# A change to a kernel

A Trainium2 kernel in raw Bass. Each change is traced through the code before it is run; then its result is given, and at the end why.

## The inputs

From the reference program:

~~~python
kernel_name = 'mk_gnn_ffn_d1_gnn_r8_a689a7'
~~~

The reference program's inputs, by name, type and shape:

~~~text
x: float32 [6250, 256]
src: int32 [100000]
dst: int32 [100000]
edge_attr_64: float32 [100000, 64]
edge_weight: float32 [100000]
L0_gnn_Wq: float32 [256, 256]
L0_gnn_bq: float32 [256]
L0_gnn_Wk: float32 [256, 256]
L0_gnn_bk: float32 [256]
L0_gnn_Wv: float32 [256, 256]
L0_gnn_bv: float32 [256]
L0_gnn_We: float32 [64, 32]
L0_gnn_be: float32 [32]
L0_gnn_Wo: float32 [256, 256]
L0_gnn_bo: float32 [256]
L0_gnn_ln1_g: float32 [256]
L0_gnn_ln1_b: float32 [256]
L0_gnn_ln2_g: float32 [256]
L0_gnn_ln2_b: float32 [256]
L0_gnn_W1: float32 [256, 1024]
L0_gnn_b1: float32 [1024]
L0_gnn_W2: float32 [1024, 256]
L0_gnn_b2: float32 [256]
L0_gnn_alpha: float32 [1]
L0_gnn_beta: float32 [1]
L0_ffn_Wg: float32 [256, 8]
L0_ffn_bg: float32 [8]
L0_ffn_W1: float32 [8, 256, 512]
L0_ffn_b1: float32 [8, 512]
L0_ffn_W2: float32 [8, 512, 256]
L0_ffn_b2: float32 [8, 256]
~~~

## The kernel

This version passes the check below. Parts that the changes do not touch are left out, as marked.

~~~python
import concourse.bass as bass
from concourse import mybir
from contextlib import ExitStack
fp32 = mybir.dt.float32
bf16 = mybir.dt.bfloat16
i32 = mybir.dt.int32
u32 = mybir.dt.uint32
ALU = mybir.AluOpType
ACT = mybir.ActivationFunctionType
AX = mybir.AxisListType
P = 128
NODES, D, HEADS, DH = 6250, 256, 8, 32
# ... lines 13 to 17 left out
WINDOWS = 50
EDGE_TILES = (EDGES + P - 1) // P
GROUP = 16
STEPS = (EDGE_TILES + WINDOWS - 1 + GROUP - 1) // GROUP * GROUP
SCOLS = (STEPS + P - 1) // P
STEPS_UP = SCOLS * P
TABLE_WINDOWS = STEPS - EDGE_TILES + 1
CHUNKS = 16
CHUNK_STEPS = STEPS // CHUNKS
CHUNK = CHUNK_STEPS * P
ACC = D + HEADS
TOKEN_WINDOWS = (NODES + P - 1) // P
PAIRS = (2 * TOKEN_WINDOWS * P + EXPERTS * (2 * P - 1)) // (2 * P)
BIG = 1e30
TINY = 1e-30
def bcast(ap, shape):
    return ap.broadcast_to(shape)
class Tools:
    def __init__(self, nc, ctx):
        self.nc, self.ctx = nc, ctx
    def sb(self, name, shape, dt=fp32):
        return self.ctx.enter_context(self.nc.sbuf_tensor(name, shape, dt))
    def ps(self, name, shape, dt=fp32):
        return self.ctx.enter_context(self.nc.psum_tensor(name, shape, dt))
    def sem(self, name):
        return self.ctx.enter_context(self.nc.semaphore(name))
def setup_phase(nc, g, a):
    with ExitStack() as ctx:
        t = Tools(nc, ctx)
        last_i = t.sb("last_i", [P, EDGE_TILES], i32)
# ... lines 48 to 66 left out
        loaded, consts, chain = t.sem("su_loaded"), t.sem("su_consts"), t.sem("su_chain")
        gathered, rows_out, rows_in = t.sem("su_gathered"), t.sem("su_rows_out"), t.sem("su_rows_in")
        tiles_known, laid, turned, evac = t.sem("su_tiles"), t.sem("su_laid"), t.sem("su_turned"), t.sem("su_evac")
        keys_out, x_in, stats = t.sem("su_keys_out"), t.sem("su_x_in"), t.sem("su_stats")
        block = ctx.enter_context(nc.Block())
        @block.sync
        def _(sp):
            sp.dma_start(last_i[:], bcast(a.last_dst, [P, EDGE_TILES])).then_inc(loaded, 16)
            sp.dma_start(g.xs, a.x.rearrange("(w p) d -> p w d", p=P)).then_inc(x_in, 16)
            sp.wait_ge(tiles_known, 1)
            with nc.allow_non_contiguous_dma(reason="two rows of 896 numbers"):
                sp.dma_start(a.steps_d[0:1, :].rearrange("o (c p) -> p (o c)", p=P), tile_i[:]).then_inc(rows_out, 16)
                sp.dma_start(a.steps_d[1:2, :].rearrange("o (c p) -> p (o c)", p=P), win_i[:]).then_inc(rows_out, 16)
            sp.wait_ge(rows_out, 32)
            sp.dma_start(g.tile_row[:], a.steps_d[0:1, :]).then_inc(rows_in, 16)
            sp.dma_start(g.win_row[0:1, LEAD:], a.steps_d[1:2, :]).then_inc(rows_in, 16)
            sp.wait_ge(laid, 1)
            sp.dma_start(a.keys_d[0:1, 1:1 + STEPS_UP * P].rearrange("o (c p e) -> p (o c) e", p=P, e=P),
                         key_g[:]).then_inc(keys_out, 16)
            sp.dma_start(a.keys_d[0:1, 0:1], pad[:]).then_inc(keys_out, 16)
            sp.wait_ge(keys_out, 32)
            sp.wait_ge(rows_in, 32)
        @block.gpsimd
        def _(pool):
            nc.gpsimd.iota(iota_tile[:], [[1, EDGE_TILES]], base=0, channel_multiplier=0,
                           allow_small_or_imprecise_dtypes=True).then_inc(consts, 1)
            nc.gpsimd.iota(iota_step[:], [[P, SCOLS]], base=0, channel_multiplier=1,
                           allow_small_or_imprecise_dtypes=True).then_inc(consts, 1)
            nc.gpsimd.iota(iota_p[:], [[0, 1]], base=0, channel_multiplier=1,
                           allow_small_or_imprecise_dtypes=True).then_inc(consts, 1)
            nc.gpsimd.iota(g.iota_row[:], [[1, P]], base=0, channel_multiplier=0,
                           allow_small_or_imprecise_dtypes=True).then_inc(consts, 1)
            nc.gpsimd.memset(pad[:], -5.0).then_inc(consts, 1)
            nc.gpsimd.memset(g.ones[:], 1.0).then_inc(consts, 1)
            nc.gpsimd.memset(g.win_row[0:1, 0:LEAD], 0).then_inc(consts, 1)
            pool.wait_ge(tiles_known, 1)
            for c in range(SCOLS):
                for into, rows in ((ends_g, a.ends_rows), (ew_g, a.ew_rows)):
                    nc.gpsimd.indirect_dma_start(
                        out=into[:, c, :], out_offset=None, in_=rows,
                        in_offset=bass.IndirectOffsetOnAxis(ap=tile_i[:, c:c + 1], axis=0)).then_inc(gathered, 16)
        @block.vector
        def _(dve):
# ... lines 110 to 114 left out
            dve.wait_ge(consts, 7)
# ... lines 116 to 133 left out
            dve.wait_ge(stats, WINDOWS)
# ... lines 135 to 141 left out
            for c in range(SCOLS):
                dve.wait_ge(turned, 3 * (c + 1))
# ... lines 144 to 149 left out
        def _(pe):
            pe.wait_ge(laid, 1)
            for c in range(SCOLS):
                if c >= 2:
                    pe.wait_ge(evac, c - 1)
                for n, rows in enumerate((rel_g, srcf_g, ew_g)):
                    nc.tensor.transpose(tp[c % 2][:, n * P:(n + 1) * P], rows[:, c, :], g.ident[:]).then_inc(turned, 1)
# ... lines 157 to 169 left out
def node_phase(nc, g, a):
    HALF = WINDOWS // 2
    with ExitStack() as ctx:
# ... lines 173 to 186 left out
        w_in, chain = t.sem("na_w_in"), t.sem("na_chain")
# ... lines 188 to 190 left out
        qkv_ready, q32_ready, zeroed = t.sem("na_qkv"), t.sem("na_q32"), t.sem("na_zeroed")
        hi_ready, rest_ready, mid_ready = t.sem("na_hi"), t.sem("na_rest"), t.sem("na_mid")
        kv_out = [t.sem("na_kv_out0"), t.sem("na_kv_out1")]
        block = ctx.enter_context(nc.Block())
# ... lines 195 to 197 left out
        def _(sp):
            with nc.allow_non_contiguous_dma(reason="two short vectors"):
                sp.dma_start(g1[:], a.ln1_g.rearrange("o (c p) -> p (o c)", p=P)).then_inc(w_in, 16)
                sp.dma_start(b1[:], a.ln1_b.rearrange("o (c p) -> p (o c)", p=P)).then_inc(w_in, 16)
            sp.dma_start(wqkv[:], a.wqkv.rearrange("(c p) n -> p c n", p=P)).then_inc(w_in, 16)
            sp.dma_start(bqkv[:], bcast(a.bqkv, [P, 3 * D])).then_inc(w_in, 16)
            sp.dma_start(be[:], bcast(a.be, [P, DH])).then_inc(w_in, 16)
            with sp.Fori(0, HALF) as i:
                for u in range(2):
                    w = i * 2 + u
                    sp.wait_ge(qkv_taken, w + 3)
                    sp.dma_start(k_w[bass.ds(w, 1), :, :].rearrange("o p d -> (o p) d"),
                                 kv[:, u, 0:D]).then_inc(kv_out[u], 16)
                    sp.dma_start(v_w[bass.ds(w, 1), :, :].rearrange("o p d -> (o p) d"),
                                 kv[:, u, D:2 * D]).then_inc(kv_out[u], 16)
            for u in range(2):
                sp.wait_ge(kv_out[u], 32 * HALF + 32)
        @block.gpsimd
        def _(pool):
            for part in g.q:
                nc.gpsimd.memset(part[:, WINDOWS:, :], 0.0).then_inc(zeroed, 1)
            pool.sem_inc(q_split, 2)
            with pool.Fori(0, HALF) as i:
                for u in range(2):
                    w = i * 2 + u
                    hi, mid, lo = (part[:, bass.ds(w, 1), :].rearrange("p o d -> p (o d)") for part in g.q)
                    pool.wait_ge(hi_ready, w + 1)
                    nc.gpsimd.tensor_tensor(rest[:, u, :], q32[:, u, :], hi, ALU.subtract).then_inc(rest_ready, 1)
                    pool.wait_ge(mid_ready, w + 1)
                    nc.gpsimd.tensor_tensor(lo, rest[:, u, :], mid, ALU.subtract).then_inc(q_split, 1)
            pool.wait_ge(zeroed, 3)
        @block.vector
        def _(dve):
# ... lines 231 to 243 left out
            dve.wait_ge(stats, WINDOWS)
# ... lines 245 to 311 left out
        def _(pe):
# ... lines 313 to 331 left out
            pe.sem_inc(xn_turned, 2)
            pe.sem_inc(qkv_ready, 2)
            pe.wait_ge(w_in, 80)
# ... lines 335 to 338 left out
UNIT = 4
UNITS = STEPS // UNIT
BODY = 4
TRIPS = UNITS // BODY
LEAD = UNIT
def gather_rows(nc, pool, table, rows, rows_in, staged, stage, carried):
    with pool.Fori(0, TRIPS) as i:
        for p in range(BODY):
            pool.wait_ge(staged, i * BODY + p + 1)
            pool.sem_inc(carried, 1)
            for s in range(UNIT):
                nc.gpsimd.indirect_dma_start(
                    out=rows[:, p, s, 0:D], out_offset=None, in_=table,
                    in_offset=bass.IndirectOffsetOnAxis(ap=stage[:, p, s:s + 1], axis=0)).then_inc(rows_in[p], 16)
def rows_landed(eng, rows_in, i, p):
    eng.wait_ge(rows_in[p], i * (16 * UNIT) + 16 * UNIT)
def values_of(nc, row, engine, first, count, most):
    _, values = nc.values_load_multi_w_load_instructions(
        row[0:1, bass.ds(first, count)], engines=[engine], min_val=0, max_val=most,
        skip_runtime_bounds_check_because="each row is worked out on the chip within these bounds, whatever the data is")
    return values
def score_phase(nc, g, a):
    with ExitStack() as ctx:
        t = Tools(nc, ctx)
        k = t.sb("k_rows", [P, BODY, UNIT, D])
        stage = t.sb("k_stage", [P, BODY, UNIT], i32)
# ... lines 365 to 373 left out
        k_free, ef_free, turned = t.sem("sc_k_free"), t.sem("sc_ef_free"), t.sem("sc_turned")
# ... lines 375 to 377 left out
        staged, selected, w_in = t.sem("sc_staged"), t.sem("sc_selected"), t.sem("sc_w_in")
        block = ctx.enter_context(nc.Block())
        ef_t = a.ef_t.rearrange("(t d) e -> t d e", d=ED)
        def load_edges(eng, name, n, p, first):
            eng.wait_ge(ef_free, n + 1)
# ... lines 383 to 387 left out
        def _(sp):
            sp.dma_start(we[:], a.We).then_inc(w_in, 16)
            with sp.Fori(0, TRIPS) as i:
                for p in range(BODY):
                    load_edges(sp, mybir.EngineType.SP, i * BODY + p, p, 0)
            for c in range(CHUNKS):
                sp.dma_start(g.gap[c * HEADS:(c + 1) * HEADS, :],
                             bcast(a.keys_d[0:1, c * CHUNK:c * CHUNK + CHUNK + 1], [HEADS, CHUNK + 1])).then_inc(keys_in, 16)
            sp.wait_ge(keys_in, 16 * CHUNKS)
        @block.gpsimd
        def _(pool):
            gather_rows(nc, pool, a.k_d, k, k_in, staged, stage, g.carried)
        @block.vector
        def _(dve):
# ... lines 402 to 405 left out
            dve.sem_inc(k_free, BODY)
            dve.sem_inc(ep_used, 2)
            dve.sem_inc(q_used, 2)
            def add_edges(i, n, slot):
                rows = k[:, slot % BODY, :, :].rearrange("p s (h d) -> p s h d", d=DH)
# ... lines 411 to 413 left out
                nc.vector.tensor_tensor(rows, rows, bcast(ep, [P, UNIT, HEADS, DH]), ALU.add).then_inc(ep_used, 1)
# ... lines 415 to 419 left out
            def select_ahead(n, slot):
                dve.wait_ge(turned, n + BODY)
                select(n + 3, slot + 3)
            def sum_heads(n, slot):
                dve.wait_ge(q_used, n + 3)
                nc.vector.tensor_reduce(out=g.scores[:, bass.ds(n * UNIT, UNIT), :],
                                        in_=k[:, slot % BODY, :, :].rearrange("p s (h d) -> p s h d", d=DH),
                                        op=ALU.add, axis=AX.X).then_inc(k_free, 1)
# ... lines 428 to 446 left out
        def _(act):
            def copy_turned(n, slot):
                act.wait_ge(turned, n + 1 + BODY)
# ... lines 450 to 452 left out
            def stage_rows(n, slot):
                act.wait_ge(k_free, n + 1)
                nc.scalar.copy(stage[:, slot % BODY, :], g.src[:, bass.ds(n * UNIT, UNIT)]).then_inc(staged, 1)
# ... lines 456 to 462 left out
            act.sem_inc(turn_copied, 2)
# ... lines 464 to 471 left out
        def _(pe):
            def turn(n, slot):
# ... lines 474 to 477 left out
                last.then_inc(turned, 1)
# ... lines 479 to 502 left out
            pe.sem_inc(ef_free, BODY)
            pe.sem_inc(turned, BODY)
            pe.sem_inc(onehotT_used, 2)
            pe.wait_ge(w_in, 16)
            turn(0, 0)
            project(0, 0, 0)
            with pe.Fori(0, TRIPS - 1) as i:
                trip(i, False)
            trip(TRIPS - 1, True)
def softmax_phase(nc, g, a):
    with ExitStack() as ctx:
        t = Tools(nc, ctx)
        sT = t.sb("sT", [P, CHUNK_STEPS, P])
        fwd = g.r1[:, 0:CHUNK]
        bwd = g.r1[:, CHUNK:2 * CHUNK]
        ends = t.sb("ends", [P, 4])
        row = t.sb("row", [1, 2, P])
        enter = t.sb("enter", [1, HEADS, CHUNKS])
# ... lines 521 to 527 stand in the diff
        gap_ready, chain = t.sem("mx_gap"), t.sem("mx_chain")
        weighted, turned, taken = t.sem("mx_weighted"), t.sem("mx_turned"), t.sem("mx_taken")
        ends_ready, row_ready, shift_ready, carry_ready = (t.sem("mx_ends"), t.sem("mx_row"),
                                                           t.sem("mx_shift"), t.sem("mx_carry"))
        max_ready, exp_ready, back, back_taken = t.sem("mx_max"), t.sem("mx_exp"), t.sem("mx_back"), t.sem("mx_back_t")
        block = ctx.enter_context(nc.Block())
        sT_flat = sT[:, :, :].rearrange("p j e -> p (j e)")
        gap = g.gap
        by_chunk = g.scores[:, :, :].rearrange("p (c j) h -> p c j h", j=CHUNK_STEPS)
        in_turn = g.r1[:, 0:CHUNK].rearrange("p (j c h) -> p j c h", c=CHUNKS, h=HEADS)
# ... lines 538 to 549 stand in the diff
            count = [0]
            def link(ins):
                count[0] += 1
                ins.then_inc(chain, 1)
                dve.wait_ge(chain, count[0])
            ew = g.ew[:, 0:STEPS].rearrange("p (c j) -> p c j", j=CHUNK_STEPS)[:, :, :, None]
            for c in range(CHUNKS):
                nc.vector.tensor_tensor(in_turn[:, :, c, :], by_chunk[:, c, :, :],
                                        bcast(ew[:, c, :, :], [P, CHUNK_STEPS, HEADS]), ALU.mult).then_inc(weighted, 1)
            link(nc.vector.tensor_tensor(bwd[:], gap[:, 1:], gap[:, 0:CHUNK], ALU.not_equal))
            link(nc.vector.tensor_scalar(gap[:, 0:CHUNK], bwd[:], -BIG, None, ALU.mult))
            for b in range(BATCHES):
                dve.wait_ge(turned, b + 1)
                nc.vector.tensor_copy(sT_flat[:, b * 512:(b + 1) * 512], tps[b % 2][:]).then_inc(taken, 1)
            dve.wait_ge(taken, BATCHES)
            def sweep(turn, gaps, data, out, last, step):
                def way(ap):
                    return ap[:, ::step] if step < 0 else ap
                link(nc.vector.tensor_tensor_scan(way(out), way(gaps), way(data), -BIG, ALU.add, ALU.max))
                link(nc.vector.tensor_copy(ends[:, 0:1], out[:, last:last + 1]))
                nc.vector.tensor_reduce(out=ends[:, 1:2], in_=gaps, op=ALU.min, axis=AX.X).then_inc(ends_ready, 1)
# ... lines 571 to 601 left out
        def _(act):
            act.wait_ge(ends_ready, 1)
            act.dma_start(gap[0:P - HEADS, CHUNK:CHUNK + 1], gap[HEADS:P, 0:1]).then_inc(gap_ready, 16)
            for b in range(BATCHES):
                if b == 0:
                    act.wait_ge(max_ready, 1)
                nc.scalar.activation(sT_flat[:, b * 512:(b + 1) * 512], sT_flat[:, b * 512:(b + 1) * 512],
                                     ACT.Exp).then_inc(exp_ready, 1)
        @block.tensor
        def _(pe):
            pe.wait_ge(weighted, CHUNKS)
            for b in range(BATCHES):
# ... lines 614 to 617 left out
                last.then_inc(turned, 1)
# ... lines 619 to 632 left out
def gather_phase(nc, g, a):
    with ExitStack() as ctx:
        t = Tools(nc, ctx)
        v = t.sb("v_rows", [P, BODY, UNIT, ACC])
        stage = t.sb("v_stage", [P, BODY, UNIT], i32)
# ... lines 638 to 640 left out
        staged, selected, weighted = t.sem("ag_staged"), t.sem("ag_selected"), t.sem("ag_weighted")
        zeroed, exp_in = t.sem("ag_zeroed"), t.sem("ag_exp_in")
        PARTS = UNIT - 1
        HALF_UNIT = UNIT // 2
        summed, added, part_added = t.sem("ag_summed"), t.sem("ag_added"), t.sem("ag_part")
        block = ctx.enter_context(nc.Block())
        @block.gpsimd
        def _(pool):
            gather_rows(nc, pool, a.v_d, v, v_in, staged, stage, g.carried)
        @block.scalar
        def _(act):
            with act.Fori(0, TRIPS) as i:
                for p in range(BODY):
                    n = i * BODY + p
                    act.wait_ge(summed, n + 2)
                    nc.scalar.copy(stage[:, p, :], g.src[:, bass.ds(n * UNIT, UNIT)]).then_inc(staged, 1)
                    nc.scalar.copy(v[:, p, :, D:ACC], g.scores[:, bass.ds(n * UNIT, UNIT), :]).then_inc(exp_in, 1)
        @block.vector
        def _(dve):
# ... lines 660 to 663 left out
            def weigh(n, p, half):
                steps = slice(half * HALF_UNIT, (half + 1) * HALF_UNIT)
                rows = v[:, p, steps, 0:D].rearrange("p s (h d) -> p s h d", d=DH)
                ex = g.scores[:, bass.ds(n * UNIT + half * HALF_UNIT, HALF_UNIT), :][:, :, :, None]
                nc.vector.tensor_tensor(rows, rows, bcast(ex, [P, HALF_UNIT, HEADS, DH]), ALU.mult).then_inc(weighted, 1)
            def add(n, slot, s, win):
                into = g.acc[:, bass.ds(win, 1), :].rearrange("p o c -> p (o c)")
                if s:
                    dve.wait_ge(part_added, n * PARTS + 4 * PARTS + s)
                else:
                    dve.wait_ge(added, n + 2)
                return nc.vector.tensor_tensor(into, into, sum_ps[slot % 2][s][:, 0:ACC],
                                               ALU.add).then_inc(added if s == PARTS else part_added, 1)
            nc.vector.memset(g.acc[:], 0.0).then_inc(zeroed, 1)
            for s in range(UNIT):
                nc.vector.memset(sum_ps[1][s][:, 0:ACC], 0.0).then_inc(zeroed, 1)
            dve.sem_inc(added, 1)
            dve.sem_inc(selected, 2)
            dve.sem_inc(part_added, 3 * PARTS)
            dve.wait_ge(zeroed, 1 + UNIT)
# ... lines 684 to 703 left out
            dve.wait_ge(added, UNITS + 2)
        @block.tensor
        def _(pe):
            pe.sem_inc(summed, 1 + BODY)
            with pe.Fori(0, TRIPS) as i:
                for p in range(BODY):
                    n = i * BODY + p
                    pe.wait_ge(selected, n + 3)
                    pe.wait_ge(exp_in, n + 1)
                    pe.wait_ge(added, n + 1)
                    for s in range(UNIT):
                        if s % HALF_UNIT == 0:
                            pe.wait_ge(weighted, n * 2 + s // HALF_UNIT + 1)
                        last = nc.tensor.matmul(sum_ps[p % 2][s][:, 0:ACC], onehot[:, p % 2, s, :], v[:, p, s, :],
                                                start=True, stop=True)
                    last.then_inc(summed, 1)
def attention_out_phase(nc, g, a):
    PAIRS_W = WINDOWS // 2
    with ExitStack() as ctx:
# ... lines 723 to 732 left out
        w_in, x_in = t.sem("ao_w_in"), [t.sem("ao_x_in0"), t.sem("ao_x_in1")]
        chain, attn_ready, turned, attnT_ready = t.sem("ao_chain"), t.sem("ao_attn"), t.sem("ao_turned"), t.sem("ao_attnT")
# ... lines 735 to 737 left out
        block = ctx.enter_context(nc.Block())
# ... lines 739 to 747 left out
        def _(sp):
            def load(n, u, i, more):
                sp.wait_ge(h0_ready, n + 1)
                sp.dma_start(xs[:, u, :, :], x_w[:, bass.ds(n * 2, 2), :]).then_inc(x_in[u], 16)
            sp.dma_start(wo[:], a.Wo.rearrange("(c p) n -> p c n", p=P)).then_inc(w_in, 16)
            sp.dma_start(bo[:, 0, :], a.bo).then_inc(w_in, 16)
            sp.dma_start(alpha[:], bcast(a.alpha, [P, 1])).then_inc(w_in, 16)
            sp.sem_inc(h0_ready, 2)
            w1, w2, b1, b2, beta, gain, bias = g.ffn_weights
            sp.dma_start(w1[:], a.W1.rearrange("(c p) n -> p c n", p=P)).then_inc(ffn_in, 16)
            sp.dma_start(w2[:], a.W2.rearrange("(c p) n -> p c n", p=P)).then_inc(ffn_in, 16)
            with nc.allow_non_contiguous_dma(reason="short vectors"):
                for into, vector in ((b1, a.b1), (gain, a.ln2_g), (bias, a.ln2_b)):
                    sp.dma_start(into[:], vector.rearrange("o (c p) -> p (o c)", p=P)).then_inc(ffn_in, 16)
            sp.dma_start(b2[:], bcast(a.b2, [P, D])).then_inc(ffn_in, 16)
            sp.dma_start(beta[:], bcast(a.beta, [P, 1])).then_inc(ffn_in, 16)
            pairs(sp, load, 0)
            sp.wait_ge(ffn_in, 112)
        @block.vector
        def _(dve):
# ... lines 768 to 778 left out
            def finish(n, u, i, more):
                if more:
                    dve.wait_ge(turned, n + 1)
# ... lines 782 to 787 left out
                for s in range(2):
                    nc.vector.bn_stats(st[:, bass.ds(n * 2 + s, 1), :], g.acc[:, bass.ds(n * 2 + s, 1), 0:D]).then_inc(stats, 1)
            dve.sem_inc(x1_ready, 2)
            dve.wait_ge(w_in, 48)
# ... lines 792 to 796 left out
            dve.wait_ge(stats, WINDOWS)
# ... lines 798 to 802 left out
        def _(act):
            def take_turned(n, u):
                act.wait_ge(turned, n + 1)
                nc.scalar.copy(attnT[:, u, :, :].rearrange("p s d -> p (s d)"), tp[u][:]).then_inc(attnT_ready, 1)
# ... lines 807 to 821 left out
        def _(pe):
            def turn(n, u):
# ... lines 824 to 828 left out
                last.then_inc(turned, 1)
# ... lines 830 to 840 left out
            pe.wait_ge(w_in, 48)
# ... lines 842 to 847 left out
def ffn_phase(nc, g, a):
# ... lines 849 to 851 left out
    with ExitStack() as ctx:
# ... lines 853 to 864 left out
        chain, xn_ready, turned, xT_ready = t.sem("ff_chain"), t.sem("ff_xn"), t.sem("ff_turned"), t.sem("ff_xT")
        h_ready, h_act, y_ready = t.sem("ff_h"), t.sem("ff_h_act"), t.sem("ff_y")
        part_ready, x2_ready, y_done, stats = t.sem("ff_part"), t.sem("ff_x2"), t.sem("ff_ydone"), t.sem("ff_stats")
        var_ready, root_ready, mv_ready = t.sem("ff_var"), t.sem("ff_root"), t.sem("ff_mv")
        block = ctx.enter_context(nc.Block())
        x_w = a.x.rearrange("(w p) d -> p w d", p=P)
        @block.sync
        def _(sp):
            sp.sem_inc(y_done, 1)
            with sp.Fori(0, HALF) as i:
                sp.wait_ge(y_done, i + 1)
                sp.dma_start(xs[:], x_w[:, bass.ds(i * 2, 2), :]).then_inc(x_in, 16)
        @block.vector
        def _(dve):
# ... lines 879 to 889 left out
            def gain(n):
                dve.wait_ge(turned, n + 1)
# ... lines 892 to 895 left out
            def trip(i, last_trip):
                if not last_trip:
                    dve.wait_ge(turned, i + 1)
                    norm(i + 1)
                    gain(i + 1)
                for s in range(2):
                    dve.wait_ge(y_ready, i * 2 + s + 3)
# ... lines 903 to 910 left out
                for s in range(2):
                    nc.vector.bn_stats(st[:, bass.ds(i * 2 + s, 1), :], g.acc[:, bass.ds(i * 2 + s, 1), 0:D]).then_inc(stats, 1)
            dve.sem_inc(part_ready, 2)
# ... lines 914 to 918 left out
            dve.wait_ge(stats, WINDOWS)
# ... lines 920 to 924 left out
        def _(act):
            act.sem_inc(h_act, HR)
            with act.Fori(0, HALF) as i:
                act.wait_ge(y_ready, i * 2 + 2)
                for f in range(FC):
                    act.wait_ge(h_ready, i * FC + f + 1)
                    nc.scalar.activation(hT[:, f, :], h_ps[f % HR][:, 0:2 * P], ACT.Gelu,
                                         bias=b1[:, f:f + 1]).then_inc(h_act, 1)
            act.wait_ge(var_ready, 1)
            nc.scalar.activation(tmp[:, 2, :], tmp[:, 2, :], ACT.Sqrt).then_inc(root_ready, 1)
        @block.tensor
        def _(pe):
            def turn(n):
# ... lines 938 to 942 left out
                last.then_inc(turned, 1)
            def trip(i, last_trip):
# ... lines 945 to 954 left out
                for s in range(2):
# ... lines 956 to 960 left out
                    last.then_inc(y_ready, 1)
            pe.sem_inc(y_ready, 2)
# ... lines 963 to 966 left out
def route_phase(nc, g, a):
    W = TOKEN_WINDOWS
    SLOTS_W = 2 * W
    HALF_E = EXPERTS // 2
    RING = 4
    with ExitStack() as ctx:
        t = Tools(nc, ctx)
# ... lines 974 to 976 left out
        gs = t.sb("gs", [P, WINDOWS, EXPERTS])
        best, chosen = t.sb("best", [P, W]), t.sb("chosen", [P, W])
        work = t.sb("work", [P, W, EXPERTS])
        hot = t.sb("hot", [P, EXPERTS, W, 2])
# ... lines 981 to 983 left out
        before = t.sb("before", [P, P])
        iota_p = t.sb("iota_p_r", [P, 1])
        ends, starts, pairs, pair_ends = (t.sb(name, [P, EXPERTS]) for name in ("ends_r", "starts_r", "pairs_r", "pair_ends"))
# ... lines 987 to 998 stand in the diff
        placed, row_ready = t.sem("rt_placed"), t.sem("rt_row")
        sent = [t.sem(f"rt_sent{r}") for r in range(RING)]
        block = ctx.enter_context(nc.Block())
        @block.sync
        def _(sp):
            sp.dma_start(wg[:], a.Wg.rearrange("(c p) n -> p c n", p=P)).then_inc(w_in, 16)
            sp.dma_start(bg[:], bcast(a.bg, [P, EXPERTS])).then_inc(w_in, 16)
            sp.dma_start(g.w1[:].rearrange("p e (c n) -> p (e c) n", c=KC),
                         a.E1.rearrange("e (c p) n -> p (e c) n", p=P)).then_inc(weights_in, 16)
            sp.dma_start(g.w2[:].rearrange("p e c n -> p (e c) n"),
                         a.E2.rearrange("e (c p) n -> p (e c) n", p=P)).then_inc(weights_in, 16)
# ... lines 1010 to 1021 stand in the diff
                pool.sem_inc(g.carried, 1)
                for k in range(2):
                    nc.gpsimd.indirect_dma_start(
                        out=a.slots_d, out_offset=bass.IndirectOffsetOnAxis(ap=stage[:, r, k:k + 1], axis=0),
                        in_=rows[:, r, :], in_offset=None).then_inc(sent[r], 16)
            with pool.Fori(0, W // RING) as i:
                for r in range(RING):
                    send(i * RING + r, r)
            for w in range(W // RING * RING, W):
                send(w, w % RING)
            for r in range(RING):
                pool.wait_ge(sent[r], 32 * len(range(r, W, RING)))
        @block.scalar
        def _(act):
            def norm_pair(n, u):
                act.wait_ge(turned, n + 1)
                for s in range(2):
                    w = n * 2 + s
                    last = nc.scalar.activation(xn[:, u, s:s + 1, :], g.acc[:, bass.ds(w, 1), 0:D], ACT.Identity,
                                                bias=g.mv2[:, 1, bass.ds(w, 1)], scale=g.mv2[:, 0, bass.ds(w, 1)])
                last.then_inc(xn_ready, 1)
            act.sem_inc(turned, 2)
            with act.Fori(0, WINDOWS // 4) as i:
                for u in range(2):
                    norm_pair(i * 2 + u, u)
# ... lines 1047 to 1054 stand in the diff
            with act.Fori(0, W // RING - 1) as i:
                for r in range(RING):
                    act.wait_ge(sent[r], i * 32 + 32)
                    norm_row(i * RING + r + RING, r)
            for w in range(W // RING * RING, W):
# ... lines 1060 to 1062 left out
        def _(dve):
# ... lines 1064 to 1068 left out
            def take_xT(n, u):
                dve.wait_ge(turned, n + 3)
# ... lines 1071 to 1076 left out
            dve.sem_inc(xT_ready, 2)
            dve.sem_inc(gs_ready, 2)
            take_xT(0, 0)
            with dve.Fori(0, WINDOWS // 4) as i:
                for u in range(2):
                    take_xT(i * 2 + u + 1, 1 - u)
                    take_gates(i * 2 + u, u)
# ... lines 1084 to 1090 stand in the diff
            experts = bcast(g.iota_row[:, None, 0:EXPERTS], by_expert)
            link(nc.vector.tensor_tensor(scores, scores, bcast(bg[:, None, :], by_expert), ALU.add))
            for k in range(2):
                link(nc.vector.tensor_reduce(out=best[:], in_=scores, op=ALU.max, axis=AX.X))
                link(nc.vector.tensor_tensor(work[:], scores, bcast(best[:, :, None], by_expert), ALU.is_equal))
                link(nc.vector.scalar_tensor_tensor(work[:], work[:], -float(EXPERTS), experts, ALU.mult, ALU.add))
                link(nc.vector.tensor_reduce(out=chosen[:], in_=work[:], op=ALU.min, axis=AX.X))
                link(nc.vector.scalar_tensor_tensor(work[:], experts, -float(EXPERTS), bcast(chosen[:, :, None], by_expert),
# ... lines 1099 to 1126 left out
            nc.vector.tensor_copy(g.place[:], place[:]).then_inc(placed, 1)
# ... lines 1128 to 1134 left out
        def _(pe):
            def turn(n, u):
# ... lines 1137 to 1142 left out
                last.then_inc(turned, 1)
# ... lines 1144 to 1151 left out
            pe.sem_inc(gate_ready, 2)
            pe.wait_ge(w_in, 32)
            turn(0, 0)
            with pe.Fori(0, WINDOWS // 4) as i:
# ... lines 1156 to 1158 left out
            gates(WINDOWS // 2 - 1, 0)
# ... lines 1160 to 1165 left out
def expert_phase(nc, g, a):
    HC = EH // P
    RING = 4
# ... lines 1169 to 1175 stand in the diff
        res = t.sb("res_m", [P, 2, 2, D])
        tp = [t.ps(f"tp_m{u}", [P, 512]) for u in range(2)]
        h_ps = [t.ps(f"h_ps_m{f}", [P, 512]) for f in range(HC)]
# ... lines 1179 to 1238 stand in the diff
                expert = expert_of(mybir.EngineType.Activation, n)
                act.wait_ge(y_ready, n + 1)
                for f in range(HC):
                    act.wait_ge(h_ready, (n + 2) * HC + f + 1)
                    nc.scalar.activation(hT[:, u, f, :], h_ps[f][:, 0:2 * P], ACT.Gelu,
                                         bias=g.b1[:, bass.ds(expert, 1), f]).then_inc(h_act, 1)
            act.sem_inc(h_act, HC)
            with act.Fori(0, PAIRS // 2) as i:
                for u in range(2):
                    hidden(i * 2 + u, u)
            for n in range(PAIRS // 2 * 2, PAIRS):
                hidden(n, n % 2)
        @block.tensor
        def _(pe):
            def turn(n, r, trip):
# ... lines 1254 to 1259 left out
                last.then_inc(turned, 1)
# ... lines 1261 to 1268 left out
            def down(n, u):
                expert = expert_of(mybir.EngineType.PE, n)
                pe.wait_ge(h_act, n * HC + 2 * HC)
                pe.wait_ge(res_ready, n + 1)
                for s in range(2):
                    for f in range(HC):
                        last = nc.tensor.matmul(y_ps[u][:, s * D:(s + 1) * D], hT[:, u, f, s * P:(s + 1) * P],
                                                g.w2[:, bass.ds(expert, 1), f, :].rearrange("p o d -> p (o d)"),
                                                start=(f == 0), stop=(f == HC - 1))
                last.then_inc(y_ready, 1)
            pe.sem_inc(y_ready, 2)
            pe.sem_inc(h_ready, 2 * HC)
# ... lines 1281 to 1283 left out
            with pe.Fori(0, (PAIRS - 2) // RING) as i:
# ... lines 1285 to 1289 left out
            for n in range((PAIRS - 2) // RING * RING, PAIRS):
                if n + 1 <= LAST:
                    up(n + 1, (n + 1) % 2)
# ... lines 1293 to 1354 stand in the diff
        g = Places()
        g.carried = t.sem("carried")
        g.ident = t.sb("ident", [P, P])
        g.iota_row = t.sb("iota_row", [P, P])
        g.ones = t.sb("ones", [1, P])
        g.mv0, g.mv1, g.mv2 = (t.sb(f"mv{n}", [P, 2, WINDOWS]) for n in range(3))
        g.r1 = t.sb("r1", [P, TABLE_WINDOWS * ACC])
        g.acc = g.r1[:, :].rearrange("p (w c) -> p w c", c=ACC)
        halves = g.r1[:, :].bitcast(bf16)
        q_size = TABLE_WINDOWS * D
        with ExitStack() as edge_ctx:
            t = Tools(nc, edge_ctx)
            g.rel = t.sb("rel", [P, STEPS_UP])
            g.ew = t.sb("ew", [P, STEPS_UP])
            g.src = t.sb("src", [P, STEPS_UP], i32)
# ... lines 1370 to 1378 left out
            with ExitStack() as q_ctx:
                q_lo = Tools(nc, q_ctx).sb("q_lo", [P, TABLE_WINDOWS, D], bf16)
# ... lines 1381 to 1386 left out
        t = Tools(nc, ctx)
        with ExitStack() as ffn_ctx:
            g.ffn_weights = ffn_weights(Tools(nc, ffn_ctx))
            attention_out_phase(nc, g, a)
            ffn_phase(nc, g, a)
        g.place = t.sb("place", [P, 2 * TOKEN_WINDOWS], i32)
        g.expert_row = t.sb("expert_row", [1, PAIRS], i32)
        g.w1 = t.sb("expert_w1", [P, EXPERTS, KC * EH])
        g.w2 = t.sb("expert_w2", [P, EXPERTS, EH // P, D])
# ... lines 1396 to 1402 stand in the diff
    import numpy as np
    import concourse.bacc as bacc
    from concourse.bass_utils import run_bass_kernel_spmd
    def get(name):
        return np.ascontiguousarray(inputs[name])
    def padded(rows, n, fill=0):
        out = np.full((n,) + rows.shape[1:], fill, rows.dtype)
        out[:rows.shape[0]] = rows
        return out
    n_edges = EDGE_TILES * P
    dst = padded(get("dst"), n_edges, WINDOWS * P - 1).reshape(EDGE_TILES, P)
    ef = padded(get("edge_attr_64"), n_edges).reshape(EDGE_TILES, P, ED)
    row = lambda name: get("L0_" + name).reshape(1, -1)
    arrays = {
        "x": padded(get("x"), WINDOWS * P),
        "ends_rows": np.concatenate([dst, padded(get("src"), n_edges).reshape(EDGE_TILES, P)], axis=1),
# ... lines 1419 to 1421 left out
        "wqkv": np.concatenate([get("L0_gnn_W" + c) for c in "qkv"], axis=1),
        "bqkv": np.concatenate([row("gnn_b" + c) for c in "qkv"], axis=1),
# ... lines 1424 to 1428 left out
        "E2": get("L0_ffn_W2"), "eb2": row("ffn_b2"),
    }
    nc = bacc.Bacc("TRN2", target_bir_lowering=False, num_devices=1)
# ... lines 1432 to 1442 stand in the diff
    result = run_bass_kernel_spmd(nc, [{"in_" + name: array for name, array in arrays.items()}], core_ids=[0])
    return np.ascontiguousarray(result.results[0]["out"][:NODES])
~~~

## The check

Each version is built for the chip and then run in the instruction-level simulator with its race detector on. The run must end, and the outputs must be finite and agree with the reference within bounds. A version can fail by a data race, a semaphore race, a deadlock, NaN or inf, wrong values, a read of memory that it has not written, or a refusal by the build. The simulator fills memory that was never written with NaN and refuses most reads of bytes that still belong to an earlier tile. The race detector takes semaphore waits and drains, with what follows from them, as order. Queue order serves between TensorE's matmuls and transposes, except in the row-tile case below; on another engine it does not order a compute instruction's write after an earlier compute instruction's read, whatever the distance. It also counts as data races, when nothing orders them, two engines on one PSUM bank and 32-partition quadrant, reads included; two matmuls from different row tiles of one tiling mode into one bank and quadrant; and two Pool instructions in which different Q7 cores both read or both write the same 16 partitions, the cores being counted from each operand's start partition. A wait on an engine's compute instruction covers its earlier compute instructions. Most reads of SBUF or PSUM bytes last written under another tensor's name are refused, padding included.

## Change 1, to the kernel above

~~~diff
--- before.py
+++ after.py
@@ -521,7 +521,7 @@
         swept = t.sb("swept", [1, HEADS, CHUNKS])
         shifted = t.sb("shifted", [1, P])
         carry = t.sb("carry", [P, 2])
-        zeros = t.sb("zeros", [P, D])
+        zeros = t.sb("zeros", [P, D + 1])
         tps = [t.ps(f"mx_ps{u}", [P, 512]) for u in range(2)]
         row_ps = t.ps("row_ps", [P, 512])
         zeroed, slots_cleared = t.sem("mx_zeroed"), t.sem("mx_cleared")
@@ -538,12 +538,14 @@
         BATCHES = CHUNK_STEPS // 4
         @block.gpsimd
         def _(pool):
-            nc.gpsimd.memset(zeros[:], 0.0).then_inc(zeroed, 1)
+            nc.gpsimd.memset(zeros[:, 0:D], 0.0).then_inc(zeroed, 1)
+            nc.gpsimd.iota(zeros[:, D:D + 1].bitcast(i32), [[0, 1]], base=TOKEN_WINDOWS * P,
+                           channel_multiplier=1).then_inc(zeroed, 1)
         @block.sync
         def _(sp):
-            sp.wait_ge(zeroed, 1)
+            sp.wait_ge(zeroed, 2)
             sp.dma_start(a.slots_d.rearrange("(b p) d -> p b d", p=P),
-                         bcast(zeros[:, None, :], [P, 2 * PAIRS, D])).then_inc(slots_cleared, 16)
+                         bcast(zeros[:, None, :], [P, 2 * PAIRS, D + 1])).then_inc(slots_cleared, 16)
             sp.wait_ge(slots_cleared, 16)
         @block.vector
         def _(dve):
@@ -987,12 +989,13 @@
         pairs_i = t.sb("pairs_i", [P, EXPERTS], i32)
         of_pair = t.sb("of_pair", [1, PAIRS])
         place = t.sb("place_f", [P, SLOTS_W])
-        rows = t.sb("rows_r", [P, RING, D])
+        rows = t.sb("rows_r", [P, RING, D + 1])
+        tokens = t.sb("tokens", [P, W], i32)
         stage = t.sb("stage_r", [P, RING, 2], i32)
         tp = [t.ps(f"tp_r{u}", [P, 512]) for u in range(2)]
         gate_ps = [t.ps(f"gate_ps{u}", [P, 512]) for u in range(2)]
         count_ps = [t.ps(f"count_ps{n}", [P, 512]) for n in range(4)]
-        w_in, weights_in = t.sem("rt_w_in"), t.sem("rt_weights_in")
+        w_in, weights_in, y_out = t.sem("rt_w_in"), t.sem("rt_weights_in"), t.sem("rt_y_out")
         xn_ready, turned, xT_ready = t.sem("rt_xn"), t.sem("rt_turned"), t.sem("rt_xT")
         gate_ready, gs_ready = t.sem("rt_gate"), t.sem("rt_gs")
         consts, chain, hot_ready, counted = t.sem("rt_consts"), t.sem("rt_chain"), t.sem("rt_hot"), t.sem("rt_counted")
@@ -1010,12 +1013,15 @@
             with nc.allow_non_contiguous_dma(reason="short vectors"):
                 sp.dma_start(g.b1[:], a.eb1.rearrange("e (c p) -> p e c", p=P)).then_inc(weights_in, 16)
             sp.dma_start(g.b2[:].rearrange("p e d -> p (e d)"), bcast(a.eb2, [P, EXPERTS * D])).then_inc(weights_in, 16)
+            sp.dma_start(a.out.rearrange("(w p) d -> p w d", p=P), g.acc[:, 0:WINDOWS, 0:D]).then_inc(y_out, 16)
             sp.wait_ge(weights_in, 64)
+            sp.wait_ge(y_out, 16)
         @block.gpsimd
         def _(pool):
             nc.gpsimd.iota(iota_p[:], [[0, 1]], base=0, channel_multiplier=1,
                            allow_small_or_imprecise_dtypes=True).then_inc(consts, 1)
             nc.gpsimd.memset(ones[:], 1.0).then_inc(consts, 1)
+            nc.gpsimd.iota(tokens[:], [[P, W]], base=0, channel_multiplier=1).then_inc(consts, 1)
             pool.wait_ge(placed, 1)
             def send(w, r):
                 pool.wait_ge(row_ready, w + 1)
@@ -1047,8 +1053,9 @@
             norm_pair(WINDOWS // 2 - 1, 0)
             act.wait_ge(placed, 1)
             def norm_row(w, r):
-                nc.scalar.activation(rows[:, r:r + 1, :], g.acc[:, bass.ds(w, 1), 0:D], ACT.Identity,
+                nc.scalar.activation(rows[:, r:r + 1, 0:D], g.acc[:, bass.ds(w, 1), 0:D], ACT.Identity,
                                      bias=g.mv2[:, 1, bass.ds(w, 1)], scale=g.mv2[:, 0, bass.ds(w, 1)])
+                nc.scalar.copy(rows[:, r, D:D + 1].bitcast(i32), tokens[:, bass.ds(w, 1)])
                 nc.scalar.copy(stage[:, r, :], g.place[:, bass.ds(w * 2, 2)]).then_inc(row_ready, 1)
             for r in range(RING):
                 norm_row(r, r)
@@ -1084,7 +1091,7 @@
             take_gates(WINDOWS // 2 - 1, 0)
             dve.wait_ge(gs_ready, WINDOWS // 2 + 2)
             dve.wait_ge(w_in, 32)
-            dve.wait_ge(consts, 2)
+            dve.wait_ge(consts, 3)
             link(nc.vector.tensor_scalar(before[:], g.iota_row[:], iota_p[:], None, ALU.is_gt))
             scores = gs[:, 0:W, :]
             by_expert = [P, W, EXPERTS]
@@ -1169,7 +1176,7 @@
     LAST = PAIRS - 1
     with ExitStack() as ctx:
         t = Tools(nc, ctx)
-        x = t.sb("x_m", [P, RING, 2, D])
+        x = t.sb("x_m", [P, RING, 2, D + 1])
         xT = t.sb("xT_m", [P, 2, KC, 2 * P])
         w1 = t.sb("w1_now", [P, 2, KC * EH])
         hT = t.sb("hT_m", [P, 2, HC, 2 * P])
@@ -1179,60 +1186,65 @@
         y_ps = [t.ps(f"y_ps_m{u}", [P, 512]) for u in range(2)]
         x_in = [t.sem(f"mo_x_in{r}") for r in range(RING)]
         turned, fed, h_ready, h_act = t.sem("mo_turned"), t.sem("mo_fed"), t.sem("mo_h"), t.sem("mo_hact")
-        y_ready, res_ready, out_done = t.sem("mo_y"), t.sem("mo_res"), [t.sem("mo_out0"), t.sem("mo_out1")]
+        y_ready, res_ready, added, left = t.sem("mo_y"), t.sem("mo_res"), t.sem("mo_added"), t.sem("mo_left")
         block = ctx.enter_context(nc.Block())
         slots = a.slots_d.rearrange("(n s p) d -> p n s d", s=2, p=P)
-        results = a.results_d.rearrange("(n s p) d -> p n s d", s=2, p=P)
         def expert_of(name, n):
             return values_of(nc, g.expert_row, name, n, 1, EXPERTS - 1)[0]
         @block.sync
         def _(sp):
             def load(n, r):
-                sp.wait_ge(turned, n + 1)
+                sp.wait_ge(left, n + 1)
                 sp.dma_start(x[:, r:r + 1, :, :], slots[:, bass.ds(n, 1), :, :]).then_inc(x_in[r], 16)
-            def store(n, u):
-                sp.wait_ge(res_ready, n + 3)
-                sp.dma_start(results[:, bass.ds(n, 1), :, :], res[:, u:u + 1, :, :]).then_inc(out_done[u], 16)
-            sp.sem_inc(turned, RING)
+            sp.sem_inc(left, RING)
             for n in range(RING):
                 load(n, n)
             with sp.Fori(0, (PAIRS - RING) // RING) as i:
                 for r in range(RING):
-                    store(i * RING + r, r % 2)
                     load(i * RING + r + RING, r)
-            for n in range((PAIRS - RING) // RING * RING, PAIRS):
-                store(n, n % 2)
-                if n + RING < PAIRS:
-                    load(n + RING, n % RING)
-            for u in range(2):
-                sp.wait_ge(out_done[u], 16 + 16 * len(range(u, PAIRS, 2)))
+            for n in range(PAIRS // RING * RING, PAIRS):
+                load(n, n % RING)
+        @block.gpsimd
+        def _(pool):
+            def add(n, r):
+                pool.wait_ge(res_ready, n + 3)
+                pool.sem_inc(g.carried, 1)
+                for s in range(2):
+                    nc.gpsimd.indirect_dma_start(
+                        out=a.out, out_offset=bass.IndirectOffsetOnAxis(ap=x[:, r, s, D:D + 1].bitcast(i32), axis=0),
+                        in_=res[:, r % 2, s, :], in_offset=None, compute_op=ALU.add).then_inc(added, 16)
+                pool.wait_ge(added, n * 32 + 32)
+                pool.sem_inc(left, 1)
+            with pool.Fori(0, PAIRS // RING) as i:
+                for r in range(RING):
+                    add(i * RING + r, r)
+            for n in range(PAIRS // RING * RING, PAIRS):
+                add(n, n % RING)
         @block.vector
         def _(dve):
             def feed(n, u, expert):
-                dve.wait_ge(turned, n + 1 + RING)
+                dve.wait_ge(turned, n + 1)
                 dve.wait_ge(h_ready, n * HC + 1)
                 nc.vector.tensor_copy(xT[:, u, :, :].rearrange("p c n -> p (c n)"), tp[u][:])
                 nc.vector.tensor_copy(w1[:, u:u + 1, :], g.w1[:, bass.ds(expert, 1), :]).then_inc(fed, 1)
-            def take(n, i, u, expert):
+            def take(n, u, expert):
                 dve.wait_ge(y_ready, n + 3)
-                dve.wait_ge(out_done[u], i * 16 + 16)
+                dve.wait_ge(left, n + RING - 1)
                 nc.vector.tensor_tensor(res[:, u, :, :], y_ps[u][:].rearrange("p (s d) -> p s d", s=2),
                                         bcast(g.b2[:, bass.ds(expert, 1), :], [P, 2, D]), ALU.add).then_inc(res_ready, 1)
             dve.sem_inc(fed, 2)
             dve.sem_inc(res_ready, 2)
-            for u in range(2):
-                dve.sem_inc(out_done[u], 16)
             for n in range(2):
                 feed(n, n, expert_of(mybir.EngineType.DVE, n))
             with dve.Fori(0, (PAIRS - 2) // 2) as i:
                 for u in range(2):
                     n = i * 2 + u
                     feed(n + 2, u, expert_of(mybir.EngineType.DVE, n + 2))
-                    take(n, i, u, expert_of(mybir.EngineType.DVE, n))
+                    take(n, u, expert_of(mybir.EngineType.DVE, n))
             for n in range((PAIRS - 2) // 2 * 2, PAIRS):
                 if n + 2 <= LAST:
                     feed(n + 2, n % 2, expert_of(mybir.EngineType.DVE, n + 2))
-                take(n, n // 2, n % 2, expert_of(mybir.EngineType.DVE, n))
+                take(n, n % 2, expert_of(mybir.EngineType.DVE, n))
         @block.scalar
         def _(act):
             def hidden(n, u):
@@ -1293,62 +1305,6 @@
                 if n + 2 <= LAST:
                     turn(n + 2, (n + 2) % RING, (n + 2) // RING)
                 down(n, n % 2)
-def combine_phase(nc, g, a):
-    W = TOKEN_WINDOWS
-    RING = 4
-    with ExitStack() as ctx:
-        t = Tools(nc, ctx)
-        rows = t.sb("rows_c", [P, RING, 2, D])
-        stage = t.sb("stage_c", [P, RING, 2], i32)
-        both = t.sb("both", [P, RING, D])
-        out = t.sb("out_c", [P, RING, D])
-        rows_in, out_done = [t.sem(f"cb_in{r}") for r in range(RING)], [t.sem(f"cb_out{r}") for r in range(RING)]
-        staged, added, out_ready = t.sem("cb_staged"), t.sem("cb_added"), t.sem("cb_ready")
-        block = ctx.enter_context(nc.Block())
-        out_w = a.out.rearrange("(w p) d -> p w d", p=P)
-        def windows(eng, step):
-            with eng.Fori(0, W // RING) as i:
-                for r in range(RING):
-                    step(i * RING + r, r, i)
-            for w in range(W // RING * RING, W):
-                step(w, w % RING, w // RING)
-        @block.gpsimd
-        def _(pool):
-            def fetch(w, r, i):
-                pool.wait_ge(staged, w + 1)
-                pool.sem_inc(g.carried, 1)
-                for k in range(2):
-                    nc.gpsimd.indirect_dma_start(
-                        out=rows[:, r, k, :], out_offset=None, in_=a.results_d,
-                        in_offset=bass.IndirectOffsetOnAxis(ap=stage[:, r, k:k + 1], axis=0)).then_inc(rows_in[r], 16)
-            windows(pool, fetch)
-        @block.scalar
-        def _(act):
-            def stage_places(w, r, i):
-                act.wait_ge(added, w + 1)
-                nc.scalar.copy(stage[:, r, :], g.place[:, bass.ds(w * 2, 2)]).then_inc(staged, 1)
-            windows(act, stage_places)
-        @block.vector
-        def _(dve):
-            def add(w, r, i):
-                dve.wait_ge(rows_in[r], i * 32 + 32)
-                nc.vector.tensor_tensor(both[:, r, :], rows[:, r, 0, :], rows[:, r, 1, :], ALU.add).then_inc(added, 1)
-                dve.wait_ge(added, w + 1 + RING)
-                dve.wait_ge(out_done[r], i * 16 + 16)
-                nc.vector.tensor_tensor(out[:, r:r + 1, :], both[:, r:r + 1, :], g.acc[:, bass.ds(w, 1), 0:D],
-                                        ALU.add).then_inc(out_ready, 1)
-            dve.sem_inc(added, RING)
-            for r in range(RING):
-                dve.sem_inc(out_done[r], 16)
-            windows(dve, add)
-        @block.sync
-        def _(sp):
-            def store(w, r, i):
-                sp.wait_ge(out_ready, w + 1)
-                sp.dma_start(out_w[:, bass.ds(w, 1), :], out[:, r:r + 1, :]).then_inc(out_done[r], 16)
-            windows(sp, store)
-            for r in range(RING):
-                sp.wait_ge(out_done[r], 16 + 16 * len(range(r, W, RING)))
 def program(nc, a):
     with ExitStack() as ctx:
         t = Tools(nc, ctx)
@@ -1396,7 +1352,6 @@
         g.b1, g.b2 = t.sb("expert_b1", [P, EXPERTS, EH // P]), t.sb("expert_b2", [P, EXPERTS, D])
         route_phase(nc, g, a)
         expert_phase(nc, g, a)
-        combine_phase(nc, g, a)
 class Places:
     pass
 def kernel(**inputs):
@@ -1432,11 +1387,10 @@
     a = Places()
     for name, array in arrays.items():
         a.__dict__[name] = nc.dram_tensor("in_" + name, array.shape, mybir.dt.from_np(array.dtype), kind="ExternalInput").ap()
-    a.out = nc.dram_tensor("out", (TOKEN_WINDOWS * P, D), fp32, kind="ExternalOutput").ap()
+    a.out = nc.dram_tensor("out", (WINDOWS * P, D), fp32, kind="ExternalOutput").ap()
     a.k_d = nc.dram_tensor("k_table", (WINDOWS * P, D), fp32, kind="Internal").ap()
     a.v_d = nc.dram_tensor("v_table", (WINDOWS * P, D), fp32, kind="Internal").ap()
-    a.slots_d = nc.dram_tensor("slots_table", (PAIRS * 2 * P, D), fp32, kind="Internal").ap()
-    a.results_d = nc.dram_tensor("results_table", (PAIRS * 2 * P, D), fp32, kind="Internal").ap()
+    a.slots_d = nc.dram_tensor("slots_table", (PAIRS * 2 * P, D + 1), fp32, kind="Internal").ap()
     a.steps_d = nc.dram_tensor("steps_scratch", (2, STEPS_UP), i32, kind="Internal").ap()
     a.keys_d = nc.dram_tensor("keys_scratch", (1, 1 + STEPS_UP * P), fp32, kind="Internal").ap()
     program(nc, a)
~~~

### Trace

1. Hunks in order.
- Softmax: `zeros` becomes [P, D+1], and its last column is an i32 iota from `TOKEN_WINDOWS * P`. The clearing DMA waits for `zeroed` 2 and writes rows of 257 words into `slots_d`.
- Route: `rows` gets a 257th word, `tokens` [P, W] i32 is new, and `y_out` covers a DMA of `g.acc` into `a.out`. `consts` now goes to 3. `norm_row` gains a copy of the token number.
- Expert: `x` gets a 257th word. `results`, `store` and `out_done` go. A Pool block adds result rows into `a.out` by indirect DMA, with semaphores `added` and `left`. `turned` loses its head start of RING.
- `combine_phase` and `results_d` go. `a.out` grows to WINDOWS*P rows.

2. Sizes. TOKEN_WINDOWS = ceil(6250/128) = 49, so `TOKEN_WINDOWS * P` = 6272. The empty-slot index is 6272+p, up to 6399, and `a.out` has 50*128 = 6400 rows. Every index is in bounds.

3. Softmax writers. The memset fills columns 0..255 and the iota fills column 256. They touch different bytes, and each increments `zeroed`. SP waits for 2, so every byte of `zeros` is written. The broadcast source only repeats, which a DMA source may do. Row b*128+p of `slots_d` thus ends in the integer 6272+p, for every b.

4. Route. Is `tokens` written before ACT reads it? The iota is Pool's third increment of `consts`. DVE waits for 3, and its later copy raises `placed`, on which ACT waits before `norm_row(0,0)`. That closes it. Token value w*128+p is below 2^24, so even fp32 arithmetic would carry it exactly. Both copy operands are [P, 1]. The following `stage` copy carries `row_ready`, and a wait on it covers the earlier ACT writes. Reuse of `rows[:, r]` still waits for `sent[r]`: at w=4, `i * 32 + 32` = 32 means both scatters of w=0 landed.

5. Base of `out`. `g.acc[:, 0:WINDOWS, 0:D]` was completed in the FFN phase, whose statistics cover all WINDOWS. Route's printed lines only read it. SP waits for `y_out` 16 before the block ends, so the adds in the next block come after the base has landed. Window 49 is zero-padded x carried through the same phases.

6. Loads in the expert phase. The first four wait for `left` 1..4, met by `sp.sem_inc(left, RING)`. Load 4 waits for 5, which needs Pool's increment after add(0). The Fori runs (PAIRS-4)//4 trips and covers up to PAIRS//4*4-1. The tail starts at PAIRS//4*4, so each n is loaded once. Does load 4 overwrite `x[:, 0]` while in use? Add(0) follows `res_ready` 3, then `y_ready` and `down(0)`, which stands behind `turn(0)` on PE. The index words in `x` are also held until `added` 32. Closed.

7. `res` reuse. take(n) waits for `left` n+3. take(0) needs 3 and take(1) needs 4, both from SP's 4. take(2) needs 5, which is add(0) finished, the last user of slot 0. A middle take(20) needs 23 = 4+19, so add(18) is done. The last take follows the same formula.

8. Can other increments meet these waits? Pool's first increment needs `res_ready` 3, hence take(0), which itself waited for `left` 3 out of SP's 4. Pool cannot precede SP. `added` rises by 32 per pair and is waited in full before the next pair, so increments of two pairs never mix.

9. Deadlock? turn(n+2) needs load n+2, which needs add(n-2), hence down(n-2), earlier on PE. For n=2, load 4 needs add(0), and down(0) is already issued. feed(n) now waits for `turned` n+1. With SP's RING removed, PE's own increments give exactly that. PE's inner lines are left out, but the diff does not alter them. No cycle appears.

10. Removed block. `combine_phase` held the waits for `rows_in`, `out_done` and `added`; its tensors and `results_d` have no other printed user. Space shrinks there and grows by 32 bytes in `x` and about 212 in route, which is small.

11. The accumulating scatters. For one pair, `add` issues s=0 and s=1 with no wait between them, and waits for `added` n*32+32 only after both. Do the two name a common row of `a.out`? Among real tokens, no: a pair belongs to one expert, and a token's two choices are different experts, so each token stands once. Within one DMA the dummy rows 6272+p differ by p, so uniqueness inside a DMA holds too.

12. Across s the dummies do not differ. Slot rows n*256+p and n*256+128+p, both empty, both hold 6272+p from step 3. Do such pairs exist? PAIRS is floor((12544 + EXPERTS*255)/256), the worst-case sum of rounded-up expert counts. Ordinary counts leave whole trailing pairs empty. A partly filled last pair with fewer than 128 tokens also has empty slots at the same p in both halves. In an empty pair, s=0 and s=1 both read, add to and rewrite all of rows 6272..6399 while both are in flight.

13. Does anything order them? Both come from Pool's queue, but the Trainium skill (DMA: Bandwidth & Descriptors) states that DMAs on one queue are not ordered, and that an accumulate holds nothing between its read and its write, so a concurrent accumulate's write can be lost. The only order is the semaphore wait, which comes after the second. The old `send` also issued two scatters without a wait, but their rows are all distinct, so its passing does not clear this overlap.

14. Could it stay harmless? The shared rows are at or above 6272, and `[:NODES]` drops them, so values up to row 6249 are unaffected. The race check concerns accesses, not the use of the result. Whether it resolves run-time row numbers of indirect DMAs is not shown, and is the main doubt.

15. Weighing. Ring counts, `left` thresholds, bounds and writers all close. The remaining fault is the unordered pair of accumulates on the dummy rows, certain to overlap once a pair is empty. The forecast is a data race in DRAM on `a.out`; failing that detection, a pass with correct values.

Verdict before the run: it fails with a data race (chance of passing: 42 in 100).

### Result

The version failed with a data race.

~~~text
RaceCondition: Single-core race (core 0)
READ(out) without proper synchronization with prior op WRITE(out) that updates mo_added to 176, but this READ only waited on mo_added >= 160. Both are SDMA packets (numbered per (queue, engine) ring, over the whole run, in the order their producers registered them): prior is packet #1786 on SWDGE queue 0 (qPoolDynamic) engine 8; current is packet #1787 on SWDGE queue 0 (qPoolDynamic) engine 8: same ring (engine 8), but no packet from #1786 up to (not including) #1787 carries DMB, and a bit on the later packet itself orders nothing before it. Remedy: DMB on the earlier packet (or one between th [cut]
Prior Instruction I-4672 :  PL DMACopy out=[dt.float32@out_set:[[256, 6400], [1, 256]]] in=[dt.float32@res_m_set+512:[[1024, 128], [1, 256]], dt.int32@x_m_set+770:[[2056, 128], [1, 1]], R[Pool_last_index_4670]] queue=qPoolDynamic mode=Copy oob_is_err=True cce_op=AluOpType.add single_packet=False ant_dge_precooked=False  update:S[mo_added]+=16
Current Instruction I-4675 :  PL DMACopy out=[dt.float32@out_set:[[256, 6400], [1, 256]]] in=[dt.float32@res_m_set+768:[[1024, 128], [1, 256]], dt.int32@x_m_set+1027:[[2056, 128], [1, 1]], R[Pool_last_index_4673]] queue=qPoolDynamic mode=Copy oob_is_err=True cce_op=AluOpType.add single_packet=False ant_dge_precooked=False  update:S[mo_added]+=16
~~~

## Trying a fix

Steps 11 to 13 found it. Offsets +512 and +768 of `res_m` are s=0 and s=1 of pair 5: 160 is five pairs' `mo_added`, and 176 adds the prior scatter's 16. The second must wait for that, because `out` lacks rows for separate dummies. The message is cut at its remedy.

~~~diff
--- before.py
+++ after.py
@@ -1209,10 +1209,10 @@
             def add(n, r):
                 pool.wait_ge(res_ready, n + 3)
-                pool.sem_inc(g.carried, 1)
                 for s in range(2):
+                    pool.sem_inc(g.carried, 1)
                     nc.gpsimd.indirect_dma_start(
                         out=a.out, out_offset=bass.IndirectOffsetOnAxis(ap=x[:, r, s, D:D + 1].bitcast(i32), axis=0),
                         in_=res[:, r % 2, s, :], in_offset=None, compute_op=ALU.add).then_inc(added, 16)
-                pool.wait_ge(added, n * 32 + 32)
+                    pool.wait_ge(added, n * 32 + s * 16 + 16)
                 pool.sem_inc(left, 1)
             with pool.Fori(0, PAIRS // RING) as i:
~~~

Each scatter's full 16 on `added` is now waited for before the next is issued, within a pair and from pair to pair, so no two accumulates on `out` are in flight together. `left` still rises only after n*32+32. The `carried` increment stands between each run-time wait and its scatter, as elsewhere. No tensor grows. The main risk is a fault in pairs after 5, or in left-out expert lines, that the stop concealed. Chance of passing: 85 in 100.

The patched version passed the check.

The pass confirms that a wait between a pair's two accumulates, with its `carried` increment, is enough; the patched version was not run on a chip. It cures the fault and keeps the change, but gives up the overlap of the two scatters even in pairs that share no row. "The second must wait" holds only while both halves name the same dummies: distinct dummy rows per half, with `out` enlarged, are another place to mend. Neither moved line was tested alone.

## Why change 1 failed

The deciding rule stands in the Trainium skill's DMA page: a DMA's read is not ordered after an earlier DMA's write, even on one queue and one engine, and an accumulate does not hold its destination bytes between its read and its write. The completion wait puts the second accumulate's read after the first one's write.

Before the change, each slot's result was stored to its own row of `results_d`, empty slots included, and VectorE did the summing after `rows_in`. No two writes shared a row.

On a chip additions could be lost, but only in rows that `[:NODES]` drops. The returned result is unharmed by the code (not run).

The trace in hindsight. Steps 11 to 13 decided it, and they hold. The result settles step 14's doubt as far as the report of a pair goes. That earlier pairs went unreported makes it likely that the checker resolves run-time rows. Pair 5 is likely the partly filled case of step 12. Step 12 rested on a guess about the expert counts, and step 9 on PE lines left out. The patched version, which keeps the `left` thresholds and the total of `added` per pair, bears out steps 6 to 9 in the simulator.

To carry over. When a gather-and-sum becomes accumulating scatters, list the row that every slot names, padding slots included. Accumulates in flight together must share no row, even one that is discarded later; where two share one, the first's completion must be waited for before the second is issued.
